# A change to a kernel

A Trainium2 kernel in raw Bass. Each change is traced through the code before it is run; then its result is given, and at the end why.

## The inputs

From the reference program:

~~~python
kernel_name = 'mk_conv_preact_d1_conv_nchw256_269d1e'
_drawn_inputs = setup_inputs
def setup_inputs(seed: int = 0):
    np.random.seed(seed)
    _w = jnp.asarray
    def _rec_inputs():
        import jax
        import jax.numpy as jnp
        _gk = jax.random.key(seed)
        x = -0.0003957 + 1 * jax.random.normal(jax.random.fold_in(_gk, 1), (16, 256, 56, 56), jnp.float32)
        return x
    x = _rec_inputs()
    def _L0_conv_setup():
        import jax, jax.numpy as jnp
        import numpy as np
        from jax import lax
        key = jax.random.key(seed)
        k1, k2, k3 = jax.random.split(key, 3)
        N, Cin, H, W = (16, 256, 56, 56)
        K, Cout, ks = (4, 256, 3)
        x = jax.random.normal(k1, (N, Cin, H, W), dtype=jnp.float32)
        weight = jax.random.normal(k2, (K, Cout, Cin, ks, ks), dtype=jnp.float32)
        att_w = jax.random.normal(k3, (K, Cin), dtype=jnp.float32) * 0.02
        att_b = jnp.zeros((K,), dtype=jnp.float32)
        return {'x': x, 'weight': weight, 'att_w': att_w, 'att_b': att_b}
    _L0_conv_all = _L0_conv_setup()
    _L0_conv_in = {k: v for k, v in _L0_conv_all.items() if k in ('weight', 'att_w', 'att_b', )}
    del _L0_conv_all
    return {
        "x": x,
        "L0_conv_weight": _L0_conv_in["weight"],
        "L0_conv_att_w": _L0_conv_in["att_w"],
        "L0_conv_att_b": _L0_conv_in["att_b"],
    }
def setup_inputs(seed=0):
    import zlib
    import numpy as np
    out = dict(_drawn_inputs(seed))
    spreads = {'L0_conv_att_b': (0.0, 0.319)}
    factors = {'L0_conv_att_w': 21.764}
    for name, (base, spread) in spreads.items():
        noise = np.random.default_rng([zlib.crc32(name.encode()), seed]).standard_normal(out[name].shape)
        drawn = base * np.exp(spread * noise) if base else spread * noise
        out[name] = jnp.asarray(drawn.astype(out[name].dtype))
    for name, factor in factors.items():
        out[name] = (out[name] * factor).astype(out[name].dtype)
    return out
~~~

## The kernel

This version passes the check below. Parts that the changes do not touch are left out, as marked.

~~~python
from contextlib import ExitStack
import concourse.bass as bass
from concourse import mybir
P = 128
N, C, H, W = 16, 256, 56, 56
K, KS = 4, 3
CT = C // P
M = 4
NC = M + KS - 1
CH = 2
CR = H // CH
TR = CR // M
U = TR * W
HP = H + 2
COLS = ((1, W), (0, W), (0, W - 1))
KX = (1, 0, 2)
GS = 8
CI = 32
JT = P // CI
TAPS = KS * P
WG = CT * KS * TAPS
EPS = 1e-5
PA, PB = 0.75, 1.5
A2, B2 = PA * PA, PB * PB
F_0, F_A, F_B = A2 * B2, 2 * A2 * (A2 - B2), 2 * B2 * (B2 - A2)
POINT = [0.0, PA, -PA, PB, -PB, None]
V_SCALE = 64.0
ATT_SCALE = 2048.0
W_TOP = 2.0 ** 14
MIX_SCALE = 2.0 ** -14
UNSCALE = 1.0 / (V_SCALE * ATT_SCALE * MIX_SCALE)
ALU = mybir.AluOpType
ACT = mybir.ActivationFunctionType
AX = mybir.AxisListType
F32 = mybir.dt.float32
F16 = mybir.dt.float16
I32 = mybir.dt.int32
ORDER = (1, 3, 2, 4, 0, 5)
SLOTS = CH * NC
GROUPS = SLOTS * CT
BANKS = 4
U_0, U_INF = F_A / F_0, F_B / PB ** 3
US = (2.0 * PA ** 3 * UNSCALE / F_A, 2.0 * UNSCALE / F_B, A2 * UNSCALE / F_A, PB * UNSCALE / F_B,
      -PA ** 3 * UNSCALE / F_A, -UNSCALE / F_B, UNSCALE / F_A, PB ** 3 * UNSCALE / F_B)
E_FIRST = [
    ("V", 0, 3), ("V", 0, 4), ("V", 0, 1), ("V", 0, 2), ("U", 0, 1), ("U", 0, 2),
    ("U", 1, 1), ("U", 1, 2), ("U", 1, 3), ("U", 1, 4), ("U", 0, 3), ("U", 0, 4),
    ("V", 1, 1), ("V", 1, 2), ("V", 0, 5), ("V", 0, 0), ("V", 1, 3), ("V", 1, 4),
    ("V", 1, 0), ("V", 1, 5),
]
E_NEXT = [
    ("V", 0, 1), ("V", 0, 2), ("V", 0, 3), ("V", 0, 4), ("U", 0, 1), ("U", 0, 2),
    ("U", 1, 1), ("U", 1, 2), ("U", 1, 3), ("U", 1, 4), ("U", 0, 3), ("U", 0, 4),
    ("V", 0, 0), ("V", 0, 5), ("V", 1, 1), ("V", 1, 2), ("V", 1, 5), ("V", 1, 3),
    ("V", 1, 4), ("V", 1, 0),
]
E_ORDER = (E_FIRST, E_NEXT)
V_LO_FIRST = [
    (0, 3), (0, 4), (0, 2), (0, 1), (0, 0), (0, 5), (1, 2), (1, 1),
    (1, 3), (1, 0), (1, 5), (1, 4),
]
V_LO_NEXT = [
    (0, 1), (0, 3), (0, 2), (0, 4), (0, 5), (0, 0), (1, 1), (1, 2),
    (1, 3), (1, 5), (1, 0), (1, 4),
]
V_LO = (V_LO_FIRST, V_LO_NEXT)
U_LO_FIRST = [
    (0, 2), (0, 1), (1, 1), (1, 2), (1, 3), (0, 3), (0, 5), (0, 0),
    (1, 4), (0, 4), (1, 5), (1, 0),
]
U_LO_NEXT = [
    (0, 1), (0, 2), (1, 1), (1, 2), (1, 3), (0, 3), (1, 4), (1, 0),
    (0, 0), (0, 4), (1, 5), (0, 5),
]
U_LO = (U_LO_FIRST, U_LO_NEXT)
V_HI_FIRST = [
# ... lines 77 to 79 left out
V_HI_NEXT = [
# ... lines 81 to 83 left out
V_HI = (V_HI_FIRST, V_HI_NEXT)
U_HI_FIRST = [
# ... lines 86 to 88 left out
U_HI_NEXT = [
# ... lines 90 to 92 left out
U_HI = (U_HI_FIRST, U_HI_NEXT)
ACT_TAKES = [
# ... lines 95 to 97 left out
DVE_TAKES = [
    ("other", 2, 0), ("other", 3, 0), ("other", 2, 1), ("edge", 4, 0), ("other", 3, 1),
    ("edge", 4, 1), ("edge", 5, 0), ("edge", 5, 1), ("rows", 3, 0), ("rows", 3, 1),
    ("other", 8, 0), ("other", 9, 0), ("rows", 9, 0), ("other", 8, 1), ("other", 9, 1),
    ("edge", 10, 0), ("edge", 10, 1), ("edge", 11, 0), ("rows", 9, 1), ("edge", 11, 1),
]
SUMS = [(0, 0), (0, 1), (1, 0), (1, 1)]
SHIFTS = [c for chunk, c in SUMS if chunk == 0]
MAXED = [1, 4, 6]
SPLIT = ((8, 7), (6, 5), (4, 3), (2, 1), (0,))
NE, NV, NU = len(E_NEXT), len(V_LO_NEXT), len(U_LO_NEXT)
NA, ND = len(ACT_TAKES), len(DVE_TAKES)
EB = 4
PART = 512
FULL, REST = divmod(WG, PART)
assert CT == 2 and CT * REST == PART and NE % EB == 0
MIX_BANKS = 3
TAKES = CT * FULL + 1
TILE_TAKES = (FULL + 1, TAKES)
MIX_UNITS = TAKES // MIX_BANKS
SLAB = JT * PART
def conv_kernel(nc, x, w, att_w, att_b, out):
    x_dram = x.rearrange("n (c p) h w -> n p c (h w)", p=P)
    out_dram = out.rearrange("n (c p) h w -> n p c (h w)", p=P)
    with ExitStack() as ctx:
        def sb(name, shape, dt):
            return ctx.enter_context(nc.sbuf_tensor(name, shape, dt))
        def sem(name):
            return ctx.enter_context(nc.semaphore(name))
        Xs = sb("X", [P, 2 * CT * (HP - 1) + 1, W], F32)
        X = [[Xs[:, i * (HP - 1):i * (HP - 1) + HP, :] for i in range(CT * b, CT * b + CT)] for b in range(2)]
        Vs = sb("Vs", [P, NC, 2, CT, U], F16)
        Us = sb("Us", [P, NC, 2, CT, CT, KS, P], F16)
        G = sb("G", [P, CT, CT, KS, TAPS], F32)
        W32 = sb("W32", [P, TAKES, SLAB], F32)
        E = sb("E", [P, EB, CT * U], F32)
        T1 = sb("T1", [P, CT * U], F32)
        T2 = sb("T2", [P, CT * U], F32)
        TA = sb("TA", [P, CT, U], F32)
        TB = sb("TB", [P, CT, U], F32)
# ... lines 138 to 149 left out
        ws = small[:, 12:16]
        us = small[:, 16:24]
        first_scale = small[:, 57:60]
        s1 = sb("s1", [P, CT, 2 * CH], F32)
        s2 = sb("s2", [P, CT, 2 * CH], F32)
        nk = small[:, 24:26]
        total = small[:, 26:28]
        unused = sb("unused", [P, CR * W // 2], mybir.dt.bfloat16)
        mv = sb("mv", [P, CT, 2], F32)
        mean = col[:, 0:CT]
# ... lines 160 to 177 left out
        D32 = sb("D32", [P, CI], F32)
        D = sb("D", [P, 2, CI], F16)
        pM = ctx.enter_context(nc.psum_tensor("pM", [P, BANKS, 512], F32))
        pG = ctx.enter_context(nc.psum_tensor("pG", [P, MIX_BANKS, PART], F32))
        pS = ctx.enter_context(nc.psum_tensor("pS", [P, 512], F32))
        W16 = W32[:, :, :].bitcast(F16)
        w_tile = [W32[:, m, :] for m in range(TAKES)]
        w_aside = [G[:, :, :, :, :].rearrange("p c o k n -> p (c o k n)")[:, PART + SLAB * i:PART + SLAB * (i + 1)]
                   for i in range(2)]
        Us16 = Us[:, :, :, :, :, :, :].rearrange("p j s c o k n -> p (j s c o k n)").bitcast(mybir.dt.bfloat16)
        bn = unused[:, 0:CT * 8 * 6 * 2].bitcast(F32).rearrange("p (c q s) -> p c q s", c=CT, q=8)
        w_in = [sem(f"w_in{m}") for m in range(TAKES)]
        small_in = sem("small_in")
        x_in = [[sem(f"x_in{chunk}{c}") for c in range(CT)] for chunk in range(CH)]
        x_added = [[sem(f"x_added{chunk}{c}") for c in range(CT)] for chunk in range(CH)]
        x_beside = [sem(f"x_beside{c}") for c in range(CT)]
        x_summed = sem("x_summed")
        stored = [[sem(f"stored{chunk}{c}") for c in range(CT)] for chunk in range(CH)]
        pads_set = sem("pads_set")
        bias_set = sem("bias_set")
        pool_step = sem("pool_step")
        w_top = sem("w_top")
        w_all = sem("w_all")
        scale_set = sem("scale_set")
        w_hi = sem("w_hi")
        w_lo = sem("w_lo")
        w_moved = [sem(f"w_moved{i}") for i in range(2)]
        w_maxed = sem("w_maxed")
        w_summed = sem("w_summed")
        us_set = sem("us_set")
        pieces_ready = sem("pieces_ready")
        shift_ready = sem("shift_ready")
        sums_ready = sem("sums_ready")
        mean_ready = sem("mean_ready")
        logits = sem("logits")
        var_ready = sem("var_ready")
        std_ready = sem("std_ready")
        pooled_ready = sem("pooled_ready")
        exp_ready = sem("exp_ready")
        att_ready = sem("att_ready")
        normed = sem("normed")
        mixed = sem("mixed")
        taps_taken = sem("taps_taken")
        e_ready = sem("e_ready")
        v_hi = sem("v_hi")
        v_lo = sem("v_lo")
        u_hi = sem("u_hi")
        u_lo = sem("u_lo")
        group_done = sem("group_done")
        act_took = sem("act_took")
        dve_took = sem("dve_took")
        dve_step = sem("dve_step")
        def rows(b, chunk, i):
            r = CR * chunk + i
            return [X[b][c][:, r:r + M * (TR - 1) + 1:M, :] for c in range(CT)]
        def out_rows(b, chunk, o, r):
            q = CR * chunk + 1 + r
            return X[b][o][:, q:q + M * (TR - 1) + 1:M, :]
        def held(b, chunk, c):
            return X[b][c][:, 1 + CR * chunk:1 + CR * (chunk + 1), :].rearrange("p r w -> p (r w)")
        def sample(ap, n):
            return ap[n] if isinstance(n, int) else ap[bass.ds(n, 1)].rearrange("n p c m -> (n p) c m")
        def tiled(ap):
            return [ap[:, c * U:(c + 1) * U].rearrange("p (t w) -> p t w", w=W) for c in range(CT)]
        def tile_rows(ap):
            return ap.rearrange("p (t w) -> p t w", w=W)
        def v_out(j, part):
            return Vs[:, j, part, :, :].rearrange("p c m -> p (c m)")
        def v_in(j, part, c, kx):
            first, last = COLS[kx]
            return tile_rows(Vs[:, j, part, c, :])[:, :, first + kx - 1:last + kx - 1]
        def of(orders, n):
            return orders[0] if isinstance(n, int) and n == 0 else orders[1]
        def e_buf(n, it):
            return E[:, of(E_ORDER, n).index(it) % EB, :]
        def u_flat(j, part, c):
            return Us[:, j, part, c].rearrange("p o k n -> p o (k n)")
        def mix_part(ap, m):
            if m == FULL:
                return ap[:, :, FULL * PART:WG]
            c, at = (0, m) if m < FULL else (1, m - FULL - 1)
            return ap[:, c, PART * at:PART * (at + 1)]
        def halves(ap):
            return ap[:, 0:CT * TAPS].rearrange("p (o n) -> p o n", o=CT)
        def bank(k, o):
            return pM[:, CT * (k % 2) + o, 0:U]
        def count(orders, n, items):
            order = of(orders, n)
            return n * len(order) + max(order.index(item) for item in items) + 1
        def act_count(n, takes):
            return n * NA + max(ACT_TAKES.index(t) for t in takes) + 1
        LAST = ([t for t in DVE_TAKES if t[1] < NC or t[0] == "other"]
                + [("rows", 9, o) for o in range(CT)] + [("edge", k, o) for k in (10, 11) for o in range(CT)])
        assert sorted(LAST) == sorted(DVE_TAKES)
        def dve_count(n, takes):
            order = LAST if isinstance(n, int) and n == N - 1 else DVE_TAKES
            return n * ND + max(order.index(t) for t in takes) + 1
        def split_in(n):
            return SPLIT[n] if n < len(SPLIT) else ()
        def split_before(n):
            return sum((split_in(i) for i in range(n)), ())
        def is_first(n):
            return isinstance(n, int) and n == 0
        block = ctx.enter_context(nc.Block())
        @block.sync
        def _(sp):
            def load(n, b, chunk, c):
                sp.dma_start(held(b, chunk, c),
                             sample(x_dram, n)[:, c, CR * W * chunk:CR * W * (chunk + 1)]).then_inc(x_in[chunk][c], 16)
            def store(n, b, chunk, o):
                sp.dma_start(sample(out_dram, n)[:, o, CR * W * chunk:CR * W * (chunk + 1)],
                             held(b, chunk, o)).then_inc(stored[chunk][o], 16)
            def epoch(n, b, more):
                for chunk in range(CH):
                    for o in range(CT):
                        sp.wait_ge(x_added[chunk][o], n * 16 + 16)
                        store(n, b, chunk, o)
                    if more:
                        for c in range(CT):
                            sp.wait_ge(stored[chunk][c], n * 16 + 16)
                            load(n + 2, b, chunk, c)
            def last_epoch(b):
                for c in range(CT):
                    sp.wait_ge(stored[CH - 1][c], (N - 1) * 16)
                    sp.dma_start(held(1 - b, CH - 1, c),
                                 sample(x_dram, N - 1)[:, c, CR * W * (CH - 1):CR * W * CH]
                                 ).then_inc(x_beside[c], 16)
                for o in range(CT):
                    sp.wait_ge(x_added[0][o], N * 16)
                    store(N - 1, b, 0, o)
                for o in range(CT):
                    sp.wait_ge(x_summed, 3 * CT)
                    sp.wait_ge(dve_took, dve_count(N - 1, [("rows", 9, o), ("edge", 10, o), ("edge", 11, o)]))
                    store(N - 1, b, CH - 1, o)
            for chunk in range(CH):
                for c in range(CT):
                    load(0, 0, chunk, c)
            sp.dma_start(attw[:, :, :], att_w.rearrange("(c p) n -> p c n", p=P)).then_inc(small_in, 16)
            sp.dma_start(attb[:, :], att_b).then_inc(small_in, 16)
            for m in range(TAKES):
                sp.dma_start(w_tile[m], w[:, m, :]).then_inc(w_in[m], 16)
            sp.wait_ge(pieces_ready, CH * CT)
            for chunk in range(CH):
                for c in range(CT):
                    load(1, 1, chunk, c)
            with sp.Fori(0, (N - 2) // 2) as i:
                epoch(i * 2, 0, True)
                epoch(i * 2 + 1, 1, True)
            epoch(N - 2, 0, False)
            last_epoch(1)
            for chunk in range(CH):
                for c in range(CT):
                    sp.wait_ge(stored[chunk][c], N * 16)
        @block.tensor
        def _(pe):
            def logits_mm(n):
                pe.wait_ge(pooled_ready, n + 1)
                for c in range(CT):
                    mm = pe.matmul(pS[:, 2 * CT:2 * CT + 1], attw[:, c, :], pooled[:, c:c + 1],
                                   start=(c == 0), stop=(c == CT - 1))
                mm.then_inc(logits, 1)
            def mix_tile(n, m):
                if not is_first(n) or m >= MIX_BANKS:
                    pe.wait_ge(taps_taken, n * TAKES + m - MIX_BANKS + 1)
                if is_first(n):
                    pe.wait_ge(w_in[m], 16)
                elif m in split_in(n - 1):
                    pe.wait_ge(w_lo, len(split_before(n - 1)) + split_in(n - 1).index(m) + 1)
                parts = ((0, 0), (0, 1), (1, 0)) if m in split_before(n) else ((None, None),)
                for a, b in parts:
                    for j in range(JT):
                        if a is None:
                            held, moved = D32[:, :], W32[:, m, PART * j:PART * (j + 1)]
                        else:
                            held, moved = D[:, a, :], W16[:, m, SLAB * b + PART * j:SLAB * b + PART * (j + 1)]
                        mm = pe.matmul(pG[CI * j:CI * (j + 1), m % MIX_BANKS, :], held, moved, start=(not a and not b),
                                       stop=(a != 0), tile_position=(0, CI * j))
                mm.then_inc(mixed, 1)
            def mix(n, u):
                if u == 0:
                    pe.wait_ge(att_ready, n + 1)
                for m in range(MIX_BANKS * u, MIX_BANKS * (u + 1)):
                    mix_tile(n, m)
            def group(n, k, o):
                chunk, at = k // NC, k % NC
                j = ORDER[at]
                if o == 0:
                    pe.wait_ge(v_lo, count(V_LO, n, [(chunk, j)]))
                    if chunk == 0:
                        pe.wait_ge(u_lo, count(U_LO, n, [(c, j) for c in range(CT)]))
                if at < 2:
                    if chunk:
                        pe.wait_ge(dve_took, dve_count(n, [("edge", k - NC + 4, o)]))
                    elif not is_first(n):
                        pe.wait_ge(dve_took, dve_count(n - 1, [("edge", k - NC + 4 + SLOTS, o)]))
                elif at < 4:
                    pe.wait_ge(act_took, act_count(n, [(k - 2, o)]))
                else:
                    pe.wait_ge(dve_took, dve_count(n, [("other", k - 2, o)]))
                i = 0
                for c in range(CT):
                    for kx in KX:
                        first, last = COLS[kx]
                        for a, b in ((0, 0), (0, 1), (1, 0)):
                            mm = pe.matmul(tile_rows(bank(k, o))[:, :, first:last], Us[:, j, a, c, o, kx, :],
                                           v_in(j, b, c, kx), start=(at < 2 and i == 0),
                                           stop=(i == 3 * KS * CT - 1), skip_group_check=True)
                            i += 1
                mm.then_inc(group_done, 1)
            def epoch(n, more):
                group(n, 0, 0)
                group(n, 0, 1)
                group(n, 1, 0)
                group(n, 1, 1)
                group(n, 2, 0)
                group(n, 2, 1)
                group(n, 3, 0)
                group(n, 3, 1)
                group(n, 4, 0)
                group(n, 4, 1)
                group(n, 5, 0)
                group(n, 5, 1)
                group(n, 6, 0)
                group(n, 6, 1)
                if more:
                    logits_mm(n + 1)
                group(n, 7, 0)
                group(n, 7, 1)
                if more:
                    mix(n + 1, 0)
                group(n, 8, 0)
                group(n, 8, 1)
                if more:
                    mix(n + 1, 1)
                group(n, 9, 0)
                group(n, 9, 1)
                if more:
                    mix(n + 1, 2)
                group(n, 10, 0)
                group(n, 10, 1)
                group(n, 11, 0)
                group(n, 11, 1)
            def keep_clock(n):
                j = V_HI[0][0][1]
                pe.wait_ge(v_hi, 1)
                for _ in range(n):
                    pe.matmul(pS[:, P:P + TAPS], Vs[:, j, 0, 0, 0:P], Vs[:, j, 0, 0, 0:TAPS], start=True, stop=True)
            pe.wait_ge(small_in, 32)
            logits_mm(0)
            pe.wait_ge(att_ready, 1)
            mix_tile(0, 0)
            mix_tile(0, 1)
            mix_tile(0, 2)
            mix_tile(0, 3)
            mix_tile(0, 4)
            mix_tile(0, 5)
            mix_tile(0, 6)
            mix_tile(0, 7)
            mix_tile(0, 8)
            keep_clock(52)
            group(0, 0, 0)
            group(0, 0, 1)
            group(0, 1, 0)
            group(0, 1, 1)
            group(0, 2, 0)
            group(0, 2, 1)
            group(0, 3, 0)
            group(0, 3, 1)
            group(0, 4, 0)
            group(0, 4, 1)
            group(0, 5, 0)
            logits_mm(1)
# ... lines 450 to 468 left out
        def _(dve):
            steps = [0]
            def step(ins):
                steps[0] += 1
                ins.then_inc(dve_step, 1)
                dve.wait_ge(dve_step, steps[0])
            def e_free(n, it):
                m = of(E_ORDER, n).index(it) - EB
                if m < 0 and is_first(n):
                    return e_buf(n, it)
                before = n if m >= 0 else n - 1
                kind, a, j = of(E_ORDER, before)[m]
                if kind == "V":
                    dve.wait_ge(v_lo, count(V_LO, before, [(a, j)]))
                else:
                    dve.wait_ge(u_lo, count(U_LO, before, [(a, j)]))
                return e_buf(n, it)
            def temps_free(n, it):
                at = of(E_ORDER, n).index(it)
                if not is_first(n) or at:
                    dve.wait_ge(e_ready, n * NE + at)
            def combine(dst, a, scale, d):
                for c in range(CT):
                    ins = dve.scalar_tensor_tensor(out=dst[c], in0=a[c], scalar=scale, in1=d[c],
                                                   op0=ALU.mult, op1=ALU.add)
                return ins
            def input_ready(n):
                dve.wait_ge(normed, n * 4 + 4)
            def v_single(n, b, chunk, j):
                it = ("V", chunk, j)
                i = 0 if j == 0 else 1
                t1 = tiled(T1)
                input_ready(n)
                temps_free(n, it)
                step(combine(t1, rows(b, chunk, i + 2), -(A2 + B2), rows(b, chunk, i + 4)))
                dst = tiled(e_free(n, it))
                combine(dst, rows(b, chunk, i), A2 * B2, t1).then_inc(e_ready, 1)
            def v_pair(n, b, chunk, j):
                q2 = B2 if j == 1 else A2
                input_ready(n)
                temps_free(n, ("V", chunk, j))
                combine(tiled(T1), rows(b, chunk, 2), -q2, rows(b, chunk, 4))
                step(combine(tiled(T2), rows(b, chunk, 1), -q2, rows(b, chunk, 3)))
                for m in range(2):
                    dst = e_free(n, ("V", chunk, j + m))
                    dve.scalar_tensor_tensor(out=dst, in0=T2[:, :], scalar=POINT[j + m], in1=T1[:, :],
                                             op0=ALU.mult, op1=ALU.add).then_inc(e_ready, 1)
            def u_pair(n, c, j):
                p = POINT[j]
                t = (T1, T2)[c]
                dve.wait_ge(taps_taken, n * TAKES + TILE_TAKES[c])
                temps_free(n, ("U", c, j))
                step(dve.scalar_tensor_tensor(out=halves(t), in0=G[:, c, :, 2, :], scalar=p * p,
                                              in1=G[:, c, :, 0, :], op0=ALU.mult, op1=ALU.add))
                for m in range(2):
                    dst = halves(e_free(n, ("U", c, j + m)))
                    scale, last = (p, ALU.subtract) if j + m == 4 else (POINT[j + m], ALU.add)
                    dve.scalar_tensor_tensor(out=dst, in0=G[:, c, :, 1, :], scalar=scale, in1=halves(t),
                                             op0=ALU.mult, op1=last).then_inc(e_ready, 1)
            def u_low(n, c, j):
                dve.wait_ge(u_hi, count(U_HI, n, [(c, j)]))
                if j in (0, 5):
                    src, scale = G[:, c, :, 0 if j == 0 else 2, :], U_0 if j == 0 else U_INF
                else:
                    src, scale = halves(e_buf(n, ("U", c, j))), 1.0
                if is_first(n):
                    dve.wait_ge(us_set, 1)
                    i = {0: 1, 5: 2}.get(j, 0)
                    scale = first_scale[:, i:i + 1]
                dve.scalar_tensor_tensor(out=u_flat(j, 1, c), in0=src, scalar=scale, in1=u_flat(j, 0, c),
                                         op0=ALU.mult, op1=ALU.subtract).then_inc(u_lo, 1)
            def v_low(n, chunk, j):
                dve.wait_ge(v_hi, count(V_HI, n, [(chunk, j)]))
                dve.tensor_tensor(v_out(j, 1), e_buf(n, ("V", chunk, j)), v_out(j, 0),
                                  ALU.subtract).then_inc(v_lo, 1)
            def first_stats(b, chunk, c):
                dve.wait_ge(x_in[chunk][c], 16)
                for q in range(M):
                    r = 1 + CR * chunk + TR * q
                    ins = dve.bn_stats(bn[:, c, M * chunk + q, :], X[b][c][:, r:r + TR, :].rearrange("p r w -> p (r w)"))
                ins.then_inc(pieces_ready, 1)
            def first_channel_stats():
                dve.wait_ge(pieces_ready, CH * CT)
                for c in range(CT):
                    ins = dve.bn_aggr(mv[:, c, :], bn[:, c, :, :])
                step(ins)
                step(dve.tensor_copy(mean, mv[:, :, 0]))
                dve.tensor_copy(own[:, :], mv[:, :, 1]).then_inc(mean_ready, 1)
            def channel_stats(n):
                dve.wait_ge(sums_ready, (n - 1) * 16 + 16)
                step(dve.tensor_reduce(total[:, :], s1[:, :, :], AX.X, ALU.add))
                step(dve.tensor_scalar(mean, total[:, :], 1.0 / (H * W), None, ALU.mult))
                step(dve.tensor_tensor(off[:, :], mean, nk[:, :], ALU.add))
                step(dve.tensor_tensor(sq[:, :], off[:, :], off[:, :], ALU.mult))
                step(dve.tensor_reduce(total[:, :], s2[:, :, :], AX.X, ALU.add))
                dve.scalar_tensor_tensor(out=own[:, :], in0=total[:, :], scalar=1.0 / (H * W), in1=sq[:, :],
                                         op0=ALU.mult, op1=ALU.subtract).then_inc(mean_ready, 1)
            def eights(ap):
                return ap[:, :].rearrange("p (g j) -> p g j", j=GS)
            def group_sums():
                step(dve.transpose(colT[:, :], col[:, :]))
                step(dve.tensor_reduce(sums8[:, :], eights(colT), AX.X, ALU.add))
                return sums8[:, :].unsqueeze(2).broadcast_to([P, CI // GS, GS])
            def group_shift(n):
                dve.wait_ge(mean_ready, n + 1)
                sums = group_sums()
                step(dve.tensor_scalar(eights(colT), sums, -1.0 / GS, None, ALU.mult))
                step(dve.transpose(nmean32[:, :], colT[:, :]))
                step(dve.tensor_tensor(off[:, :], mean, nmean, ALU.add))
                step(dve.tensor_tensor(sq[:, :], off[:, :], off[:, :], ALU.mult))
                step(dve.tensor_tensor(spread, sq[:, :], own[:, :], ALU.add))
            def group_variance(n):
                sums = group_sums()
                step(dve.tensor_scalar(eights(colT), sums, 1.0 / GS, EPS, ALU.mult, ALU.add))
                dve.transpose(var32[:, :], colT[:, :]).then_inc(var_ready, 1)
            def norm_scale(n):
                dve.wait_ge(std_ready, n + 1)
                step(dve.reciprocal(rs0[:, :], std0[:, :]))
                step(dve.tensor_tensor(quo[:, :], var, rs0[:, :], ALU.mult))
                step(dve.tensor_tensor(std[:, :], quo[:, :], std0[:, :], ALU.add))
                step(dve.reciprocal(rs1[:, :], std[:, :]))
                step(dve.tensor_scalar(rstd[:, :], rs1[:, :], 2.0 * V_SCALE, None, ALU.mult))
                dve.tensor_tensor(shift[:, :], nmean, rstd[:, :], ALU.mult)
                dve.scalar_tensor_tensor(out=pooled[:, :], in0=off[:, :], scalar=2.0, in1=rs1[:, :],
                                         op0=ALU.mult, op1=ALU.mult).then_inc(pooled_ready, 1)
            def attention(n):
                dve.wait_ge(exp_ready, n + 1)
                step(dve.tensor_scalar(ex1[:, :], ex[:, :], 1.0, None, ALU.add))
                step(dve.reciprocal(att[:, :], ex1[:, :]))
                if not is_first(n):
                    dve.wait_ge(mixed, n * TAKES)
                ins = dve.tensor_scalar(D32[:, :], sel[:, :], att[:, 0:1], ATT_SCALE, ALU.mult, ALU.mult)
                whole = len(split_before(n)) < TAKES
                if not is_first(n):
                    step(ins)
                    step(dve.tensor_copy(D[:, 0, :], D32[:, :]))
                    ins = dve.tensor_tensor(D[:, 1, :], D32[:, :], D[:, 0, :], ALU.subtract)
                    if whole:
                        step(ins)
                        ins = dve.tensor_scalar(D32[:, :], D32[:, :], ws[:, 2:3], None, ALU.mult)
                ins.then_inc(att_ready, 1)
            def take_other(n, k, o):
                i = k % NC - 2
                dst = (TA, TB)[i][:, o, :]
                dve.wait_ge(act_took, act_count(n, [(k, o), (k - 2, o)]))
                dve.scalar_tensor_tensor(out=dst, in0=bank(k, o), scalar=us[:, 4 + i:5 + i], in1=dst,
                                         op0=ALU.mult, op1=ALU.add).then_inc(dve_took, 1)
            def add_rows(n, b, k, o):
                dve.wait_ge(dve_took, dve_count(n, [("other", k - 1, o), ("other", k, o)]))
                for r, src, scale in ((2, TB, B2), (1, TA, 1.0 / A2)):
                    y = out_rows(b, k // NC, o, r)
                    ins = dve.scalar_tensor_tensor(out=y, in0=tile_rows(src[:, o, :]), scalar=scale, in1=y,
                                                   op0=ALU.mult, op1=ALU.add)
                ins.then_inc(dve_took, 1)
            def take_edge(n, b, k, o):
                even = k % NC == 4
                src, col, r = (TB, 6, 0) if even else (TA, 7, M - 1)
                dve.wait_ge(dve_took, dve_count(n, [("other", k - 1 if even else k - 3, o)]))
                if k == NC - 1:
                    dve.wait_ge(e_ready, count(E_ORDER, n, [("V", 1, j) for j in range(NC)]))
                dve.wait_ge(group_done, n * GROUPS + CT * k + o + 1)
                dve.scalar_tensor_tensor(out=out_rows(b, k // NC, o, r), in0=tile_rows(bank(k, o)),
                                         scalar=us[:, col:col + 1], in1=tile_rows(src[:, o, :]),
                                         op0=ALU.mult, op1=ALU.add).then_inc(dve_took, 1)
            def add_x(b, o):
                dve.wait_ge(x_beside[o], 16)
                dve.wait_ge(dve_took, dve_count(N - 1, [("rows", 9, o)]))
                q = CR * (CH - 1) + 1
                both = [X[i][o][:, q:q + CR, :].rearrange("p (t r) w -> p t r w", r=M) for i in (b, 1 - b)]
                y, x = [half[:, :, 1:M - 1, :].rearrange("p t r w -> p t (r w)") for half in both]
                dve.tensor_tensor(y, y, x, ALU.add).then_inc(x_summed, 1)
                for src, r in ((TB, 0), (TA, M - 1)):
                    dve.tensor_tensor(tile_rows(src[:, o, :]), tile_rows(src[:, o, :]), both[1][:, :, r, :],
                                      ALU.add).then_inc(x_summed, 1)
            def last_takes(b):
                for o in range(CT):
                    add_rows(N - 1, b, 9, o)
                for o in range(CT):
                    add_x(b, o)
                dve.wait_ge(x_summed, 3 * CT)
                for k in (10, 11):
                    for o in range(CT):
                        take_edge(N - 1, b, k, o)
            def epoch(n, b, more):
                v_single(n, b, 0, 5)
                u_low(n, 1, 0)
                u_low(n, 0, 0)
                u_low(n, 0, 4)
                u_low(n, 1, 5)
                v_pair(n, b, 1, 1)
                v_low(n, 0, 5)
                v_low(n, 0, 0)
                take_other(n, 2, 0)
                v_single(n, b, 1, 5)
                u_low(n, 0, 5)
                v_low(n, 1, 1)
                take_other(n, 3, 0)
                take_other(n, 2, 1)
                v_low(n, 1, 2)
                take_edge(n, b, 4, 0)
                v_pair(n, b, 1, 3)
                take_other(n, 3, 1)
                if more:
                    channel_stats(n + 1)
                    group_shift(n + 1)
                take_edge(n, b, 4, 1)
                if more:
                    group_variance(n + 1)
                v_single(n, b, 1, 0)
                if more:
                    norm_scale(n + 1)
                v_low(n, 1, 3)
                take_edge(n, b, 5, 0)
                v_low(n, 1, 5)
                take_edge(n, b, 5, 1)
                v_low(n, 1, 0)
                add_rows(n, b, 3, 0)
                if len(split_in(n)) > 0:
                    w_low(n, 0)
                v_low(n, 1, 4)
                if more:
                    attention(n + 1)
                if len(split_in(n)) > 1:
                    w_low(n, 1)
                add_rows(n, b, 3, 1)
                if more:
                    v_pair(n + 1, 1 - b, 0, 1)
                    v_pair(n + 1, 1 - b, 0, 3)
# ... lines 697 to 701 left out
                take_other(n, 9, 0)
                if more:
                    add_rows(n, b, 9, 0)
                take_other(n, 8, 1)
                if more:
                    u_low(n + 1, 0, 1)
                    u_low(n + 1, 0, 2)
                take_other(n, 9, 1)
                if more:
                    v_low(n + 1, 0, 4)
                    u_pair(n + 1, 1, 1)
                    u_pair(n + 1, 1, 3)
                    u_low(n + 1, 1, 1)
                    take_edge(n, b, 10, 0)
                    take_edge(n, b, 10, 1)
                    take_edge(n, b, 11, 0)
                    add_rows(n, b, 9, 1)
                    u_low(n + 1, 1, 2)
                    u_pair(n + 1, 0, 3)
                    u_low(n + 1, 1, 3)
                    u_low(n + 1, 0, 3)
                    take_edge(n, b, 11, 1)
                    v_single(n + 1, 1 - b, 0, 0)
                    u_low(n + 1, 1, 4)
                if not more:
                    last_takes(b)
            def w_max(i):
                dve.wait_ge(w_in[i], 16)
                dve.tensor_reduce(wmax[:, i:i + 1], w_tile[i], AX.X, ALU.max,
                                  apply_absolute_value=True).then_inc(w_maxed, 1)
            def norm_too(n, b, chunk, c):
                dve.wait_ge(pooled_ready, n + 1)
                y = held(b, chunk, c)
                dve.tensor_scalar(y, y, rstd[:, c:c + 1], shift[:, c:c + 1], ALU.mult, ALU.add).then_inc(normed, 1)
            def w_bound():
                if MAXED:
                    dve.wait_ge(w_maxed, len(MAXED))
                if len(MAXED) < TAKES:
                    dve.wait_ge(w_summed, TAKES - len(MAXED))
                dve.tensor_reduce(wtop[:, :], wmax[:, :], AX.X, ALU.max).then_inc(w_top, 1)
            def w_scale():
                dve.wait_ge(w_all, 1)
                step(dve.tensor_scalar(ws[:, 0:1], wall[:, :], 2.0 ** -100, None, ALU.max))
                step(dve.reciprocal(ws[:, 1:2], ws[:, 0:1]))
                step(dve.tensor_scalar(ws[:, 2:3], ws[:, 1:2], W_TOP, None, ALU.mult))
                dve.tensor_scalar(ws[:, 2:3].bitcast(I32), ws[:, 2:3].bitcast(I32), 0x7F800000, None,
                                  ALU.bitwise_and).then_inc(scale_set, 1)
            def unscales():
                dve.wait_ge(scale_set, 1)
                step(dve.reciprocal(ws[:, 3:4], ws[:, 2:3]))
                for i, scale in enumerate((1.0, U_0, U_INF)):
                    dve.tensor_scalar(first_scale[:, i:i + 1], ws[:, 2:3], scale, None, ALU.mult)
                for i, scale in enumerate(US):
                    ins = dve.tensor_scalar(us[:, i:i + 1], ws[:, 3:4], scale, None, ALU.mult)
                ins.then_inc(us_set, 1)
            def w_low(n, at):
                m = split_in(n)[at]
                dve.wait_ge(w_hi, len(split_before(n)) + at + 1)
                dve.scalar_tensor_tensor(out=W16[:, m, SLAB:2 * SLAB], in0=w_aside[at], scalar=ws[:, 2:3],
                                         in1=W16[:, m, 0:SLAB], op0=ALU.mult, op1=ALU.subtract).then_inc(w_lo, 1)
            dve.memset(Xs[:, 0:2 * CT * (HP - 1) + 1:HP - 1, :], 0.0).then_inc(pads_set, 1)
            dve.memset(col[:, :], 0.0).then_inc(pads_set, 1)
# ... lines 764 to 866 left out
        def _(act):
            def slot_done(n, k):
                act.wait_ge(group_done, n * GROUPS + CT * (k + 1))
            def v_high(n, chunk, j):
                at = ORDER.index(j)
                if chunk:
                    slot_done(n, at)
                elif not is_first(n):
                    slot_done(n - 1, NC + at)
                act.wait_ge(e_ready, count(E_ORDER, n, [("V", chunk, j)]))
                act.copy(v_out(j, 0), e_buf(n, ("V", chunk, j))).then_inc(v_hi, 1)
            def u_high(n, c, j):
# ... lines 879 to 883 left out
                else:
                    act.wait_ge(e_ready, count(E_ORDER, n, [("U", c, j)]))
                    src, scale = halves(e_buf(n, ("U", c, j))), 1.0
                if is_first(n):
# ... lines 888 to 891 left out
            def take_first(n, k, o):
                dst = (TA, TB)[k % NC]
                act.wait_ge(group_done, n * GROUPS + CT * k + o + 1)
                edge, at = (5, 3) if k % NC == 0 else (4, 3)
                if k >= NC:
                    act.wait_ge(dve_took, dve_count(n, [("edge", edge, o), ("rows", at, o)]))
                elif is_first(n):
                    act.wait_ge(us_set, 1)
                else:
                    act.wait_ge(dve_took, dve_count(n - 1, [("edge", NC + edge, o), ("rows", NC + at, o)]))
                act.activation(dst[:, o, :], bank(k, o), ACT.Copy,
                               scale=us[:, k % NC:k % NC + 1]).then_inc(act_took, 1)
            def take_pair(n, b, k, o):
                chunk = k // NC
                act.wait_ge(group_done, n * GROUPS + CT * k + o + 1)
                act.wait_ge(e_ready, count(E_ORDER, n, [("V", chunk, j) for j in range(NC)]))
                act.activation(out_rows(b, chunk, o, 2 if k % NC == 2 else 1), tile_rows(bank(k, o)), ACT.Copy,
                               scale=us[:, k % NC:k % NC + 1]).then_inc(act_took, 1)
            def take_taps(n, m):
                if m == 0 and not is_first(n):
                    act.wait_ge(u_lo, n * NU)
                if not is_first(n):
                    for at, first in enumerate((1, FULL)):
                        if m == first and len(split_in(n - 1)) > at:
                            act.wait_ge(w_lo, len(split_before(n - 1)) + at + 1)
                act.wait_ge(mixed, n * TAKES + m + 1)
                src = pG[:, m % MIX_BANKS, :]
# ... lines 919 to 922 left out
            def norm(n, b, chunk, c):
                act.wait_ge(pooled_ready, n + 1)
                y = X[b][c][:, 1 + CR * chunk:1 + CR * (chunk + 1), :]
                act.activation(y, y, ACT.Identity, bias=shift[:, c:c + 1], scale=rstd[:, c:c + 1]).then_inc(normed, 1)
            def sums(n, b, chunk, c):
                act.wait_ge(mean_ready, n)
                src = held(b, chunk, c)
# ... lines 930 to 945 left out
            def root(n):
                act.wait_ge(var_ready, n + 1)
                act.activation(std0[:, :], var, ACT.Sqrt).then_inc(std_ready, 1)
            def exponential(n):
                act.wait_ge(logits, n + 1)
                act.activation(ex[:, :], pS[:, 2 * CT:2 * CT + 1], ACT.Exp, bias=nattb[:, 0:1],
                               scale=-1.0).then_inc(exp_ready, 1)
            def w_sum(i, before):
                act.wait_ge(w_in[i], 16)
                act.activation(Us16[:, SLAB * before:SLAB * (before + 1)], w_tile[i], ACT.Abs,
                               accum_out=wmax[:, i:i + 1]).then_inc(w_summed, 1)
            def w_aside_too(n):
                act.wait_ge(u_lo, (n + 1) * NU)
                act.wait_ge(mixed, (n + 1) * TAKES)
                for at, m in enumerate(split_in(n)):
                    act.dma_start(w_aside[at], w_tile[m]).then_inc(w_moved[at], 16)
            def w_high(n, at):
                m = split_in(n)[at]
                act.wait_ge(w_moved[at], 16 * (1 + sum(len(split_in(i)) > at for i in range(n))))
                act.activation(W16[:, m, 0:SLAB], w_aside[at], ACT.Copy, scale=ws[:, 2:3]).then_inc(w_hi, 1)
            def bias():
                act.wait_ge(small_in, 32)
                act.mul(nattb[:, :], attb[:, :], -1.0).then_inc(bias_set, 1)
                act.wait_ge(bias_set, 1)
            def epoch(n, b, more):
                u_high(n, 0, 0)
                u_high(n, 1, 3)
# ... lines 973 to 1138 left out
        def _(pool):
            def add_input(n, b, chunk, o):
                k = NC * chunk
                pool.wait_ge(dve_took, dve_count(n, [("rows", k + 3, o), ("edge", k + 4, o), ("edge", k + 5, o)]))
                pool.dma_start(held(b, chunk, o), sample(x_dram, n)[:, o, CR * W * chunk:CR * W * (chunk + 1)],
                               accum_op=ALU.add).then_inc(x_added[chunk][o], 16)
            def epoch(n, b, chunks):
                for chunk in range(chunks):
                    for o in range(CT):
                        add_input(n, b, chunk, o)
            pool.memset(sel[:, :], 0.0).then_inc(pool_step, 1)
            for k in range(K):
                pool.wait_ge(pool_step, k + 1)
                pool.affine_select(out=sel[:, :], in_=sel[:, :], compare_op=ALU.not_equal, fill=1.0, base=-CI * k,
                                   pattern=[[-1, CI]], channel_multiplier=1).then_inc(pool_step, 1)
            pool.wait_ge(w_top, 1)
            pool.partition_all_reduce(wall[:, :], wtop[:, :], P, bass.bass_isa.ReduceOp.max).then_inc(w_all, 1)
            with pool.Fori(0, (N - 2) // 2) as i:
                epoch(i * 2, 0, CH)
                epoch(i * 2 + 1, 1, CH)
            epoch(N - 2, 0, CH)
            epoch(N - 1, 1, CH - 1)
def kernel(x, L0_conv_weight, L0_conv_att_w, L0_conv_att_b):
# ... lines 1162 to 1176 left out
    args = [nc.dram_tensor(n, a.shape, F32, kind="ExternalInput").ap() for n, a in arrays.items()]
    args.append(nc.dram_tensor("out_dram", (N, C, H, W), F32, kind="ExternalOutput").ap())
# ... lines 1179 to 1181 left out
~~~

## The check

Each version is built for the chip and then run in the instruction-level simulator with its race detector on. The run must end, and the outputs must be finite and agree with the reference within bounds. A version can fail by a data race, a semaphore race, a deadlock, NaN or inf, wrong values, a read of memory that it has not written, or a refusal by the build. The simulator fills memory that was never written with NaN and refuses most reads of bytes that still belong to an earlier tile. The race detector takes semaphore waits and drains, with what follows from them, as order. Queue order serves between TensorE's matmuls and transposes, except in the row-tile case below; on another engine it does not order a compute instruction's write after an earlier compute instruction's read, whatever the distance. It also counts as data races, when nothing orders them, two engines on one PSUM bank and 32-partition quadrant, reads included; two matmuls from different row tiles of one tiling mode into one bank and quadrant; and two Pool instructions in which different Q7 cores both read or both write the same 16 partitions, the cores being counted from each operand's start partition. A wait on an engine's compute instruction covers its earlier compute instructions. Most reads of SBUF or PSUM bytes last written under another tensor's name are refused, padding included.

## Change 1, to the kernel above

~~~diff
--- before.py
+++ after.py
@@ -39,6 +39,7 @@
 SLOTS = CH * NC
 GROUPS = SLOTS * CT
 BANKS = 4
+TILES = (0, 5, TR)
 U_0, U_INF = F_A / F_0, F_B / PB ** 3
 US = (2.0 * PA ** 3 * UNSCALE / F_A, 2.0 * UNSCALE / F_B, A2 * UNSCALE / F_A, PB * UNSCALE / F_B,
       -PA ** 3 * UNSCALE / F_A, -UNSCALE / F_B, UNSCALE / F_A, PB ** 3 * UNSCALE / F_B)
@@ -205,6 +206,8 @@
         w_maxed = sem("w_maxed")
         w_summed = sem("w_summed")
         us_set = sem("us_set")
+        upper_done = sem("upper_done")
+        upper_rows = sem("upper_rows")
         pieces_ready = sem("pieces_ready")
         shift_ready = sem("shift_ready")
         sums_ready = sem("sums_ready")
@@ -305,10 +308,21 @@
                 for o in range(CT):
                     sp.wait_ge(x_added[0][o], N * 16)
                     store(N - 1, b, 0, o)
-                for o in range(CT):
-                    sp.wait_ge(x_summed, 3 * CT)
+                sp.wait_ge(x_summed, 3 * CT)
+                for o in range(CT - 1):
                     sp.wait_ge(dve_took, dve_count(N - 1, [("rows", 9, o), ("edge", 10, o), ("edge", 11, o)]))
                     store(N - 1, b, CH - 1, o)
+                o = CT - 1
+                sp.wait_ge(dve_took, dve_count(N - 1, [("rows", 9, o), ("edge", 10, o)]))
+                for part in range(2):
+                    if part:
+                        sp.wait_ge(dve_took, dve_count(N - 1, [("edge", 11, o)]))
+                    else:
+                        sp.wait_ge(upper_rows, 1)
+                    m0, m1 = (M * W * t for t in TILES[part:part + 2])
+                    at = CR * W * (CH - 1)
+                    sp.dma_start(out_dram[N - 1][:, o, at + m0:at + m1],
+                                 held(b, CH - 1, o)[:, m0:m1]).then_inc(stored[CH - 1][o], 16)
             for chunk in range(CH):
                 for c in range(CT):
                     load(0, 0, chunk, c)
@@ -327,7 +341,7 @@
             last_epoch(1)
             for chunk in range(CH):
                 for c in range(CT):
-                    sp.wait_ge(stored[chunk][c], N * 16)
+                    sp.wait_ge(stored[chunk][c], (N + (chunk == CH - 1 and c == CT - 1)) * 16)
         @block.tensor
         def _(pe):
             def logits_mm(n):
@@ -384,6 +398,19 @@
                                            stop=(i == 3 * KS * CT - 1), skip_group_check=True)
                             i += 1
                 mm.then_inc(group_done, 1)
+            def last_group():
+                k, o, j = SLOTS - 1, CT - 1, ORDER[NC - 1]
+                pe.wait_ge(dve_took, dve_count(N - 1, [("other", k - 2, o)]))
+                for part in range(2):
+                    t0, t1 = TILES[part:part + 2]
+                    for c in range(CT):
+                        for kx in KX:
+                            first, last = COLS[kx]
+                            for a, b in ((0, 0), (0, 1), (1, 0)):
+                                mm = pe.matmul(tile_rows(bank(k, o))[:, t0:t1, first:last], Us[:, j, a, c, o, kx, :],
+                                               v_in(j, b, c, kx)[:, t0:t1, :], start=False,
+                                               stop=(c == CT - 1 and kx == KX[-1] and a == 1), skip_group_check=True)
+                    mm.then_inc(group_done if part else upper_done, 1)
             def epoch(n, more):
                 group(n, 0, 0)
                 group(n, 0, 1)
@@ -416,7 +443,10 @@
                 group(n, 10, 0)
                 group(n, 10, 1)
                 group(n, 11, 0)
-                group(n, 11, 1)
+                if more:
+                    group(n, 11, 1)
+                else:
+                    last_group()
             def keep_clock(n):
                 j = V_HI[0][0][1]
                 pe.wait_ge(v_hi, 1)
@@ -640,15 +670,31 @@
                 for src, r in ((TB, 0), (TA, M - 1)):
                     dve.tensor_tensor(tile_rows(src[:, o, :]), tile_rows(src[:, o, :]), both[1][:, :, r, :],
                                       ALU.add).then_inc(x_summed, 1)
+            def last_edge(b):
+                k, o = SLOTS - 1, CT - 1
+                dve.wait_ge(dve_took, dve_count(N - 1, [("other", k - 2, o)]))
+                dve.wait_ge(e_ready, count(E_ORDER, N - 1, [("V", 1, j) for j in range(NC)]))
+                for part in range(2):
+                    t0, t1 = TILES[part:part + 2]
+                    if part:
+                        dve.wait_ge(group_done, N * GROUPS)
+                    else:
+                        dve.wait_ge(upper_done, 1)
+                    dve.scalar_tensor_tensor(out=out_rows(b, CH - 1, o, M - 1)[:, t0:t1, :],
+                                             in0=tile_rows(bank(k, o))[:, t0:t1, :], scalar=us[:, 7:8],
+                                             in1=tile_rows(TA[:, o, :])[:, t0:t1, :], op0=ALU.mult,
+                                             op1=ALU.add).then_inc(dve_took if part else upper_rows, 1)
             def last_takes(b):
                 for o in range(CT):
                     add_rows(N - 1, b, 9, o)
                 for o in range(CT):
                     add_x(b, o)
                 dve.wait_ge(x_summed, 3 * CT)
-                for k in (10, 11):
+                for k in (SLOTS - 2, SLOTS - 1):
                     for o in range(CT):
-                        take_edge(N - 1, b, k, o)
+                        if (k, o) != (SLOTS - 1, CT - 1):
+                            take_edge(N - 1, b, k, o)
+                last_edge(b)
             def epoch(n, b, more):
                 v_single(n, b, 0, 5)
                 u_low(n, 1, 0)
~~~

### Trace

1. Hunks in order.
- `TILES = (0, 5, TR)`: with TR = 28 // 4 = 7 this is (0, 5, 7), tile-row ranges 0:5 and 5:7.
- New semaphores `upper_done`, `upper_rows`.
- SP `last_epoch`: the `x_summed` wait is hoisted; the store of chunk 1, o = 1 becomes two DMAs on `stored[1][1]`.
- SP tail: the final wait on `stored[1][1]` becomes (N + 1) * 16.
- PE `last_group`: group k = 11, o = 1 becomes two runs of matmuls into `bank(11, 1)`, incrementing `upper_done`, then `group_done`.
- PE `epoch`: calls `last_group()` when `more` is false.
- DVE `last_edge`: two `scalar_tensor_tensor` reads of `bank(11, 1)` and `TA`, writing `out_rows`, incrementing `upper_rows`, then `dve_took`.
- DVE `last_takes`: skips `take_edge(15, b, 11, 1)` and calls `last_edge`.

2. Shapes and operands. `bank(k, o)` is `pM[:, CT * (k % 2) + o, 0:U]`; for k = 11, o = 1 the bank index is 2 * 1 + 1 = 3. U = 7 * 56 = 392 fp32. Part 0 covers columns 0..279 of bank 3, part 1 columns 280..391, both on all 128 partitions. `v_in(j, b, c, kx)` has shape [128, 7, width], and `[:, t0:t1, :]` gives [128, 5, width] and [128, 2, width], matching the output slices for widths 55, 56, 55. The DVE operation has one PSUM input (`in0`), `in1` in SBUF, an fp32 pointer scalar `us[:, 7:8]` and an SBUF output. All are legal for their engines. The column 7, source `TA` and row M - 1 = 3 equal what `take_edge` picks for odd k.

3. Who calls `last_group`? The calls of PE `epoch` are left out. DVE `last_takes` is tied to N - 1 through `if not more`, and the printed `last_group` uses N - 1 = 15 in its counts.

4. PE waits. The replaced `group(15, 11, 1)` has at = 5 and o = 1, so it skips the `v_lo` and `u_lo` waits and makes only `pe.wait_ge(dve_took, dve_count(n, [("other", k - 2, o)]))`. `last_group` makes the same wait for ("other", 9, 1). The `v_lo` wait for (1, 5) stays in `group(n, 11, 0)`, which runs just before on the same sequencer. No wait is lost.

5. Accumulation. The old group had `start=(at < 2 and i == 0)`, false for at = 5, so it added onto slots 7 and 9 in bank 3. The new matmuls use `start=False` as well. The Trainium skill, page "PSUM — Partial Sum Buffer", states that a matmul without the first flag adds where the written-bit is set, and that the last flag changes nothing. Slot 7 set the bits over columns 0..391, so each part adds 2 * 3 * 3 = 18 matmuls onto its columns. Each element receives the same terms in the same order, so the values are unchanged.

6. Counts. `group_done` still gains one per group, reaching N * GROUPS = 16 * 24 = 384 on the last matmul of part 1; the old wait was 15 * 24 + 22 + 1 + 1 = 384. `LAST` has 9 + 4 + 2 + 4 entries by a first count; recount: entries with t[1] < 6 are other 2 (2), other 3 (2), edge 4 (2), edge 5 (2), rows 3 (2) = 10, then other 8 and 9 give 4, rows 9 give 2, edges give 4, total 20 = ND. Base is 300. ("other", 9, 1) is 314, rows 9 are 315 and 316, edges (10,0), (10,1), (11,0), (11,1) are 317, 318, 319, 320. DVE issues them in that order, with part 1 of `last_edge` giving 320. Part 0 increments `upper_rows` only, so the count is intact.

7. Bank 3 between PE and DVE. The PE stream is:
- part 0: 18 matmuls into columns 0..279, the last with `then_inc(upper_done, 1)`;
- part 1: 18 matmuls into columns 280..391, the last with `then_inc(group_done, 1)`.
The only wait in `last_group` stands before the `for part` loop. The DVE stream is `dve.wait_ge(upper_done, 1)`, then a read of `tile_rows(bank(k, o))[:, 0:5, :]`. Does anything order this read against the part 1 matmuls? DVE part 0 waits on `dve_took` 314, `e_ready`, `upper_done` 1, and earlier, in `take_edge(15, b, 11, 0)`, on `group_done` 360 + 22 + 0 + 1 = 383. All of these are met by PE instructions that precede part 1. The wait on 384 comes only after the part 0 read. In the other direction PE never waits on `upper_rows`; only SP does. So the DVE read of bank 3 and the PE writes of part 1 to bank 3 have no order either way, on all four quadrants. The columns are disjoint, but the same skill page says two engines on one bank and quadrant collide even at different addresses, and the check counts this pairing as a data race. The gap is in the semaphore graph, so it exists on every schedule.

8. DVE neighbours. `last_edge` reads `TA[:, 1, :]`, last written by `add_x`; `dve.wait_ge(x_summed, 3 * CT)` precedes it and covers all 6 increments. The wait names ("other", 9, 1) where `take_edge` named k - 3 = 8; 314 is later than 313 and covers it. The outputs are rows 29 + 3 + 4t of `X[1][1]`, t in 0..4, then 5..6; the two parts share no bytes, and the `e_ready` wait orders them after the reads of those rows by the V transforms.

9. SP stores. m0, m1 are 0, 1120 for part 0 and 1120, 1568 for part 1; 5 * 4 * 56 = 1120 and 28 * 56 = 1568, with `at` = 1568, ending at 3136 = H * W. Part 0 holds chunk rows 0..19. Rows r = 0 come from edge (10, 1), covered by `dve_took` 318; r = 1, 2 by `x_summed` 6; r = 3 by `upper_rows` 1. Part 1 waits for 320. The part 0 DMA reads no row that DVE part 1 writes (rows 23 and 27). The o = 0 store waits for 319.

10. `stored[1][1]` with two DMAs in flight. Fifteen earlier stores give 240; the wait at the head of `last_epoch` for (N - 1) * 16 = 240 passes before either new DMA is issued. The two add 32, and the final wait is 17 * 16 = 272, the full sum. No wait stands at 256, so no ambiguous value is awaited.

11. Deadlock? PE needs 314, which DVE gives before `add_rows` and `add_x`. DVE needs `upper_done` and 384, which PE gives with no further wait. SP needs only DVE progress. There is no cycle.

12. Weighing. Shapes, counts, values, stores and progress all close. The one open finding is step 7: DVE reads bank 3 after `upper_done` while TensorE goes on writing the part 1 columns of bank 3 with no semaphore between them. It is certain on every schedule and comes in the last epoch, with no earlier fault on the printed lines. The run is expected to stop with a data race, a PSUM bank conflict on `pM[:, 3]`.

Verdict before the run: it fails with a data race (chance of passing: 4 in 100).

### Result

The version failed with a data race.

~~~text
PsumBankConflict: PSUM bank conflict (core 0): DVE READ(pM) and the earlier PE WRITE(pM) both use PSUM bank 3, partitions 0-31, and nothing orders them: the earlier instruction is PE instruction #8542 and engine DVE is only synchronized with PE instructions through #8524.
Prior Instruction I-9623 :  PE Matmult out=[dt.float32@pM_set+1816:[[2048, 128], [56, 2], [1, 55]]] in=[dt.float16@Vs_set+8513:[[9408, 128], [56, 2], [1, 55]], dt.float16@Us_set+18304:[[18432, 128], [1, 128]]] start_tensor_calc=False stop_tensor_calc=True tile_size=(128, 128) tile_position=(0, 0)  update:S[group_done]++1
Current Instruction I-14007 : DVE TensorScalarPtr wait:S[upper_done]>=1 out=[dt.float32@X_set+11368:[[12824, 128], [224, 5], [1, 56]]] in=[dt.float32@pM_set+1536:[[2048, 128], [1, 280]], dt.float32@small_set+23:[[72, 128], [1, 1]], dt.float32@TA_set+392:[[784, 128], [1, 280]]] op0=AluOpType.mult reverse0=False op1=AluOpType.add reverse1=False apply_transpose=False is_tensor_scalar_addr=False is_scalar_tensor_tensor=True is_tensor_tensor_scan=False negate_second_output=False  update:S[upper_rows]++1
~~~

## Trying a fix

Step 7 found it: PE #8542, at `pM` offset 1816 = 3 * 512 + 280, is part 1's last matmul; #8524, 18 earlier, ends part 0. PE must wait for DVE's `upper_rows` before part 1; bank 3's sums from slots 7 and 9 keep part 1 there.

~~~diff
--- before.py
+++ after.py
@@ -404,4 +404,6 @@
                 for part in range(2):
                     t0, t1 = TILES[part:part + 2]
+                    if part:
+                        pe.wait_ge(upper_rows, 1)
                     for c in range(CT):
                         for kx in KX:
~~~

Part 1's writes now follow the DVE read that increments `upper_rows`, and DVE's second read still follows `group_done` 384. The read behind `upper_rows` needs only part 0 and earlier groups, so no cycle arises. No count moves: SP and PE both wait for the same single increment. The early store stays. The remaining risk is a fault that the first one hid, perhaps in the two final DMAs; steps 9 and 10 speak against it. Chance of passing: 94 in 100.

The patched version passed the check.

The passing run confirms that ordering part 1 after the read behind `upper_rows` suffices; the patched version was not run on a chip. It cures the fault and keeps the early store. It gives up the overlap of VectorE's first read with part 1's matmuls. "keep part 1 there" is too strong: its terms could go to another free PSUM bank, if VectorE also added what bank 3 holds. "needs only part 0 and earlier groups" is true of TensorE's work alone: the read behind `upper_rows` also needs the `x_beside` loads, through `add_x`, and SP issues these before it waits for `upper_rows`.

## Why change 1 failed

The deciding rule comes from the Trainium skill, page "PSUM — Partial Sum Buffer": two engines may not touch one bank and quadrant at once, even on disjoint columns. Before the change, `take_edge` waited for `group_done` of the whole group.

By that page, a chip would be harmed where the accesses overlap in time: it raises `PSUM_COLLISION` (status 1004) and the colliding reads are mostly wrong (not run).

The trace in hindsight. Step 7 decided it, and its pair is the one in the message. Its sentence "All of these are met by PE instructions that precede part 1" is wrong in part: VectorE itself raises `dve_took` and `e_ready`. Only `upper_done` and `group_done` 383 come from TensorE, both before part 1, so the finding holds.

Step 3 rested on the left-out calls of PE `epoch`. The message settles that doubt, since I-9623 has the two-row shape `[56, 2]` that `last_group` gives part 1. It also confirms step 8's output row: `X_set+11368` = (3 * 57 + 32) * 56.

The first run stopped at the conflict, so it did not test steps 9 to 11. The SP stores and `stored` counts of steps 9 and 10 stand unchanged in the patched version, which passed. Step 11's "with no further wait" no longer holds there, because TensorE now waits for `upper_rows`; that wait adds no cycle. Step 11's "SP needs only DVE progress" is false as written: `last_epoch` also waits for `stored` and for `x_added`, which the DMAs issued from Pool raise. Its finding that there is no cycle holds.

To carry over. When a matmul group is split so that another engine can read the first part early, compute the PSUM bank of each part. If TensorE writes that bank and quadrant again after the early semaphore without waiting for the read, disjoint columns do not protect the read.
